# A change to a kernel

A Trainium2 kernel in raw Bass. Each change is traced through the code before it is run; then its result is given, and at the end why.

## The inputs

The reference program's inputs, by name, type and shape:

~~~text
x: float32 [50000, 256]
src: int32 [12500]
dst: int32 [12500]
edge_attr_256: float32 [12500, 256]
L0_gnn_W1: float32 [256, 512]
L0_gnn_b1: float32 [512]
L0_gnn_bn_gamma: float32 [512]
L0_gnn_bn_beta: float32 [512]
L0_gnn_W2: float32 [512, 256]
L0_gnn_b2: float32 [256]
L0_gnn_ln_w: float32 [256]
L0_gnn_ln_b: float32 [256]
L0_gnn_gn_w: float32 [256]
L0_gnn_gn_b: float32 [256]
L0_gnn_gn_ms: float32 [256]
L1_gnn_W: float32 [256, 256]
L1_gnn_M: float32 [256, 256]
~~~

## The kernel

This version passes the check below. Parts that the changes do not touch are left out, as marked.

~~~python
import concourse.bass as bass
from concourse import mybir
from contextlib import ExitStack
import math
FP32 = mybir.dt.float32
FP32R = mybir.dt.float32r
I32 = mybir.dt.int32
ALU = mybir.AluOpType
ACT = mybir.ActivationFunctionType
NODES, CH, HID, EDGES = 50000, 256, 512, 12500
P = 128
T = 4
GC = P * T
WHOLE = NODES // GC
NG = WHOLE + 1
# ... lines 16 to 18 left out
KC = CH // P
HC = HID // P
EP = P - 1
ET = -(-EDGES // EP)
# ... lines 23 to 37 left out
def is_int(k):
    return isinstance(k, int)
def inside(at, n):
    return not is_int(at[0]) or 0 <= at[0] < n
def after(eng, sem, count):
    if not is_int(count) or count > 0:
        eng.wait_ge(sem, count)
def group_shape(k):
    return (LAST, T) if is_int(k) and k == NG - 1 else (P, T)
# ... lines 47 to 49 left out
def group_rows(table, k):
    return table[bass.ds(k * GC, columns(k)), :].rearrange("(p t) c -> p t c", t=T)
def group_block(table, k):
    return table[k] if is_int(k) else table[bass.ds(k, 1)].rearrange("a p b n -> (a p) b n")
def xh_part(block):
    return block[:, 0, :].rearrange("p (t c) -> p t c", t=T)
# ... lines 56 to 69 left out
GU, EU = 6, 6
EH = EU // 2
AHEAD = 9
LAST_IDS = 10
def mixed_rounds(eng, group, edge, group_flush, edge_flush):
    def one_round(i):
        for u in range(GU):
            group(back((i * GU + u, u, i, GU), -AHEAD))
            edge((i * EU + u, u, i, EU))
    full = NG // GU
# ... lines 80 to 85 left out
    left = [("g", k) for k in range(full * GU + AHEAD, NG + group_flush)]
    tiles = [("e", t) for t in range(full * EU, ET + edge_flush)]
    for j in range(max(len(left), len(tiles))):
        for kind, k in left[j:j + 1] + tiles[j:j + 1]:
            if kind == "g":
                group((k, k % GU, k // GU, GU))
            else:
                edge((k, k % EU, k // EU, EU))
def gnn_kernel(nc, x, src, dst, edge_attr, W1, b1, bn_gamma, bn_beta, W2, b2, ln_w, ln_b,
# ... lines 95 to 105 left out
    with ExitStack() as ctx:
# ... lines 107 to 118 left out
        bank = [ctx.enter_context(nc.psum_tensor(f"bank{i}", [P, 512], FP32)) for i in range(2)]
# ... lines 120 to 123 left out
        eps = sb("eps", [P, 1])
        W1s = sb("W1s", [P, KC, HID])
        W2s = sb("W2s", [P, HC, CH])
        W1h = sb("W1h", [P, KC, HID], FP32R, scope=weights, side="right")
        W1l = sb("W1l", [P, KC, HID], FP32R, scope=weights, side="right")
        W2h = sb("W2h", [P, HC, CH], FP32R, scope=weights, side="right")
        W2l = sb("W2l", [P, HC, CH], FP32R, scope=weights, side="right")
# ... lines 131 to 142 left out
        mh = sb("mh", [P, 2])
# ... lines 144 to 188 left out
        x_in = [sem(f"x_in{s}") for s in range(GU)]
# ... lines 190 to 195 left out
        gram_done = sem("gram_done")
# ... lines 197 to 214 left out
        q_done = sem("q_done")
        corr_done = sem("corr_done")
        ones_made = sem("ones_made")
        index_made = sem("index_made")
        spots_made = sem("spots_made")
        spot_parts = sem("spot_parts")
        split_loaded = sem("split_loaded")
        split_done = sem("split_done")
# ... lines 223 to 225 left out
        with ExitStack() as scope:
            xr = sb("xr", [P, GU, T, CH], scope=scope)
# ... lines 228 to 261 left out
            st6 = sb("st6", [P, GU, T, 6], scope=scope)
            mv = sb("mv", [P, GU, T, 2], scope=scope)
            sd = sb("sd", [P, GU, T], scope=scope)
# ... lines 265 to 279 left out
        def turn_over(pe, target, times):
            for _ in range(times):
                pe.matmul(target, ident[:], W1s[:, 0, :], start=True, stop=True)
# ... lines 283 to 292 left out
        sums_made = sem("sums_made")
        NU = 4
        AU = 2
        KEPT = 2 * NU
        MOST = NG - 7
        kept = ctx.enter_context(ExitStack())
        xy_kept = sb("xy_kept", [P, KEPT, 2, T * CH], scope=kept)
        def stays(k):
            return is_int(k) and k < KEPT
# ... lines 302 to 311 left out
        blocks = W2s[:].rearrange("p a b -> p (a b)")
        staged = [WM[:].rearrange("p a b c -> p (a b c)"), W1s[:].rearrange("p a b -> p (a b)")]
        x2_in = [sem(f"x2_in{s}") for s in range(NU)]
# ... lines 315 to 342 left out
        with ExitStack() as scope, nc.Block() as block:
# ... lines 344 to 356 left out
            def xbuf(k):
                return xh_part(xy_kept[:, k, :, :]) if stays(k) else xr2[:, k % NU, :, :]
            def ybuf(k):
                return y_part(xy_kept[:, k, :, :]) if stays(k) else yr[:, k % AU, :, :]
# ... lines 361 to 367 left out
            def _(sp):
                def group(at):
                    if not inside(at, NG):
                        return
                    k = at[0]
                    s, _ = ring(at, GU)
                    p, n = group_shape(k)
                    after(sp, h_done, k - GU + 1)
                    sp.dma_start(xr[0:p, s, 0:n, :], group_rows(x, k)).then_inc(x_in[s], 16)
                def edge(at):
                    if inside(at, ET):
                        t = at[0]
                        s, _ = ring(at, EU)
                        after(sp, msg_done, t - EU + 1)
                        n = EREST if is_int(t) and t == ET - 1 else EP
                        lead = 0 if is_int(t) and t == 0 else 1
                        here = bass.ds(t * EP - lead, n + lead)
                        sp.dma_start(e_ea[1 - lead:1 + n, s, :], edge_attr[here, :],
                                     cond=unsorted_sp < 1).then_inc(ea_in[s], 16)
                        sp.dma_start(e_ea[1 - lead:1 + n, s, :], sorted_attr[here, :],
                                     cond=unsorted_sp > 0).then_inc(ea_in[s], 16)
                        sp.dma_start(e_bc[:, s, :], dst_columns(t)).then_inc(ea_in[s], 16)
                    at = back(at, 8)
                    if inside(at, ET):
                        t = at[0]
                        s, _ = ring(at, EU)
                        sp.wait_ge(tot_kept, t + 1)
                        sp.dma_start(sum_table[bass.ds(t * P, P), :], e_tot[:, s, 0:CH]).then_inc(sum_out[s], 16)
                sp.wait_ge(pads, 1)
                full = EP * (ET - 1)
                for tile, table, shift in ((dst_rows, dst, 0), (src_rows, src, 0)):
                    sp.dma_start(tile[0:ET - 1, 1:P],
                                 table[shift:shift + full].rearrange("(t p) -> t p", p=EP)).then_inc(idx_loaded, 16)
                    sp.dma_start(tile[ET - 1:ET, 1:1 + EREST - shift],
                                 table[full + shift:EDGES].rearrange("(a p) -> a p", a=1)).then_inc(idx_loaded, 16)
                group((0, 0, 0, GU))
                sp.wait_ge(no_rows_made, 1)
                sp.dma_start(id_table.rearrange("(p t) a -> p (t a)", t=COLS), no_rows[:]).then_inc(ids_clear, 16)
                for k in range(1, 4):
                    group((k, k, 0, GU))
# ... lines 408 to 411 left out
                    for tile, table, shift in ((src_rows, sorted_src, 0), (dst_rows, sorted_dst, 0),
                                               (next_rows, sorted_dst, 1)):
                        sp.dma_start(tile[0:ET - 1, 1:P], table[shift:shift + full, :].rearrange(
                            "(t p) a -> t (p a)", p=EP)).then_inc(rows_again, 16)
                        sp.dma_start(tile[ET - 1:ET, 1:1 + EREST - shift], table[full + shift:EDGES, :].rearrange(
                            "(a p) b -> a (p b)", a=1)).then_inc(rows_again, 16)
                    sp.wait_ge(rows_again, 96)
                sp.wait_ge(rows_float, 1)
                sp.dma_start(dst_table.rearrange("(t p) -> t p", p=P), dst_rows[:]).then_inc(dst_out, 16)
                for k in range(4, GU):
                    group((k, k, 0, GU))
                sp.dma_start(W1s[:], W1.rearrange("(k p) n -> p k n", p=P)).then_inc(split_loaded, 16)
                sp.dma_start(W2s[:], W2.rearrange("(k p) n -> p k n", p=P)).then_inc(split_loaded, 16)
                sp.wait_ge(dst_out, 16)
                sp.wait_ge(index_made, 1)
                for k in range(GU, AHEAD):
                    group((k, k % GU, k // GU, GU))
                mixed_rounds(sp, group, edge, 0, 8)
                def load_turned(k):
                    if not exists(k) or by_tensor(k):
                        return
                    if k == 3:
                        sp.wait_ge(q_made, 1)
                    sp.wait_ge(ht_out[k % 2], 16 * QUADS * exchanges(k))
                    after(sp, tl_kept, k - 1)
                    sp.dma_start(staged[k % 2], ht_table[k % 2].rearrange("b p c q n -> (b p) (c q n)")
                                 ).then_inc(ht_in[k % 2], 16)
                def load_rows(k):
                    if not exists(k):
                        return
                    p, n = group_shape(k)
                    if k < KEPT + NU:
                        after(sp, h2n_done, k - NU + 1)
                    else:
                        sp.wait_ge(xh_out[k % NU], 16 * (k // NU - KEPT // NU))
                    sp.dma_start(xbuf(k)[0:p, 0:n, :], group_rows(x, k)).then_inc(x2_in[k % NU], 16)
                def store_rows(k):
# ... lines 449 to 452 left out
                    sp.dma_start(xh_part(group_block(xy_table, k))[0:p, 0:n, :],
# ... lines 454 to 464 left out
                    sp.wait_ge(blocks_made, blocks_until(k))
                    after(sp, ht_in[k % 2], 16 * (exchanges(k) - 1))
                    for q in range(QUADS):
                        sp.dma_start(ht_table[k % 2, :, :, :, q, :].rearrange("b p c n -> p c b n"),
                                     blocks[q * SQ:(q + 1) * SQ, :].rearrange("p (c b n) -> p c b n", c=KC, b=QUADS)
                                     ).then_inc(ht_out[k % 2], 16)
                def clear_slots(t):
                    if not 0 <= t < ET:
                        return
                    if t == 0:
                        sp.wait_ge(blank_made, 1)
                    sp.dma_start(x1d_table[t * P:(t + 1) * P, :], blank[:]).then_inc(slots_clear, 16)
                sp.wait_ge(gram_done, NG)
                for k in range(3):
                    load_rows(k)
                sp.wait_ge(ids_clear, 16)
                sp.wait_ge(ids_set, 1)
                sp.dma_start(ids[:, 0:COLS], id_table.rearrange("(p t) a -> p (t a)", t=COLS)).then_inc(ids_in, 16)
                sp.wait_ge(corr_done, ET)
                for s in range(EU):
                    sp.wait_ge(sum_out[s], 16 * (-(-(ET - s) // EU)))
                for k in range(-2, NG + 3):
                    load_turned(k + 2)
                    load_rows(k + 5)
                    store_rows(k + 2)
                    store_y(k - 2)
                    clear_slots(k - 1)
# ... lines 492 to 498 left out
            def _(pool):
# ... lines 500 to 530 left out
                with pool.If(pool.value_load(unsorted[0:1, 0:1], min_val=0, max_val=1) > 0):
# ... lines 532 to 548 left out
                    def move(t, n):
                        if not is_int(t) or t > 0:
# ... lines 551 to 609 left out
            def _(act):
                def group(at):
                    one = back(at, 1)
                    if inside(one, NG):
                        k = one[0]
                        s, _ = ring(one, GU)
                        p, n = group_shape(k)
                        act.wait_ge(var_done, k + 1)
                        after(act, rc_done, k - GU + 1)
                        act.activation(sd[0:p, s, 0:n], mv[0:p, s, 0:n, 1], ACT.Sqrt,
                                       bias=eps[0:p, :]).then_inc(sd_done, 1)
                    two = back(at, 2)
                    if inside(two, NG):
                        k = two[0]
                        s, _ = ring(two, GU)
                        h, _ = ring(two, GH)
                        p, n = group_shape(k)
                        act.wait_ge(nb_done, k + 1)
                        after(act, gram_done, k - GH + 1)
                        for j in range(n):
                            last = act.activation(hr[0:p, h, j, 0:CH], xr[0:p, s, j, :], ACT.Relu,
                                                  bias=nmr[0:p, bass.ds(k * T + j, 1)],
                                                  scale=rstd[0:p, bass.ds(k * T + j, 1)])
                        last.then_inc(h_done, 1)
# ... lines 634 to 641 left out
                def edge(at):
                    if is_int(at[0]) and at[0] == 4:
# ... lines 644 to 655 left out
                    if inside(one, ET):
# ... lines 657 to 660 left out
                        act.activation(esd[:, s, :], emv[:, s, :, 1], ACT.Sqrt,
                                       bias=eps[:]).then_inc(esd_done, 1)
                    two = back(at, 2)
                    if inside(two, ET):
# ... lines 665 to 667 left out
                        after(act, tot_made, t - EU + 1)
                        after(act, q_done, t - EU + 1)
                        act.activation(e_hs[:, s, :], e_s[:, s, :], ACT.Relu,
                                       bias=enb[:, s, 0:1], scale=er[:, s, 0:1])
                        act.activation(e_hd[:, s, 0:CH], e_d[:, s, :], ACT.Relu,
                                       bias=enb[:, s, 1:2], scale=er[:, s, 1:2]).then_inc(ehn_done, 1)
                act.wait_ge(pads, 1)
                full = EP * (ET - 1)
                act.dma_start(next_rows[0:ET - 1, 1:P],
                              dst[1:1 + full].rearrange("(t p) -> t p", p=EP)).then_inc(idx_loaded, 16)
                act.dma_start(next_rows[ET - 1:ET, 1:EREST],
                              dst[full + 1:EDGES].rearrange("(a p) -> a p", a=1)).then_inc(idx_loaded, 16)
                act.wait_ge(consts, 1)
                for k in range(AHEAD):
                    group((k, k % GU, k // GU, GU))
                row = 0
                for v, n in ((b1, 4), (bn_gamma, 4), (bn_beta, 4), (b2, 2), (ln_w, 2), (ln_b, 2),
                             (gn_w, 2), (gn_b, 2), (gn_ms, 2)):
                    act.dma_start(vec_rows[row:row + n, :], v.rearrange("(t p) -> t p", p=P)).then_inc(vec_loaded, 16)
                    row += n
                mixed_rounds(act, group, edge, 2, 5)
                def norm(k):
                    if not exists(k):
                        return []
                    p, n = group_shape(k)
                    def piece(j):
                        if j == 0:
                            act.wait_ge(x2_in[k % NU], 16 * (k // NU + 1))
                            after(act, h2_done, k - AU + 1)
                            after(act, xh2_done, k - AU + 1)
                        one = act.activation(hr2[0:p, k % AU, j, :], xbuf(k)[0:p, j, :], ACT.Relu,
                                             bias=nmr[0:p, k * T + j:k * T + j + 1],
# ... lines 700 to 703 left out
                def hidden(k, m):
# ... lines 705 to 709 left out
                    act.activation(r32[:, m, 0:n], z_ps[m][:, 0:n], ACT.Relu, bias=bnC[:, m:m + 1],
# ... lines 711 to 718 left out
                def keep_y(k):
# ... lines 720 to 727 left out
                    for c in range(KC):
                        last = act.activation(ybuf(k)[:, c, 0:n], y_ps[s][c][:, 0:n], ACT.Identity,
                                              bias=b2v[:, c:c + 1])
# ... lines 731 to 755 left out
                def step(k):
                    keep_y(k - 2)
                    pieces = norm(k + 3)
                    hidden(k, 0)
                    high(k, 0)
                    keep_high(k + 1)
                    for piece in pieces[0:2]:
                        piece()
                    hidden(k, 1)
                    for piece in pieces[2:4]:
                        piece()
                    hidden(k, 2)
                    high(k, 2)
                    hidden(k, 3)
                act.wait_ge(sums_made, 1)
                for c in range(KC):
                    act.activation(Dm[:, c * CH:(c + 1) * CH], B[c][:, 0:CH], ACT.Copy, scale=1.0 / N)
                    act.activation(sums[:, 2 + c:3 + c], B[c][:, CH:CH + 1], ACT.Copy, scale=1.0 / N)
                act.activation(sums[:, 0:1], G[:, CH:CH + 1], ACT.Copy, scale=1.0 / N)
                act.activation(sums[:, 1:2], G[:, CH + 1 + P:CH + 2 + P], ACT.Copy,
                               scale=1.0 / N).then_inc(d_copied, 1)
                for k in range(2):
                    for piece in norm(k):
                        piece()
                act.wait_ge(var_made, 1)
                act.activation(small[:, 4, :], small[:, 3, :], ACT.Sqrt, bias=eps[:]).then_inc(sdev_made, 1)
                keep_high(0)
                act.wait_ge(bn_ready, 1)
# ... lines 784 to 787 left out
            def _(dve):
                def group(at):
                    if inside(at, NG):
                        k = at[0]
                        s, used = ring(at, GU)
                        p, n = group_shape(k)
                        dve.wait_ge(x_in[s], 16 * (used + 1))
                        for j in range(n):
                            last = dve.bn_stats(st6[0:p, s, j, :], xr[0:p, s, j, :])
                        last.then_inc(st_done, 1)
                    two = back(at, 2)
                    if inside(two, NG):
                        k = two[0]
                        s, _ = ring(two, GU)
                        p, n = group_shape(k)
                        dve.wait_ge(sd_done, k + 1)
                        dve.reciprocal(rstd[0:p, bass.ds(k * T, n)], sd[0:p, s, 0:n]).then_inc(rc_done, 1)
                    one = back(at, 1)
                    if inside(one, NG):
                        k = one[0]
                        s, _ = ring(one, GU)
                        p, n = group_shape(k)
                        after(dve, sd_done, k - GU + 1)
                        dve.wait_ge(st_done, k + 1)
                        dve.nop(nofuse=True)
                        for j in range(n):
                            last = dve.bn_aggr(mv[0:p, s, j, :], st6[0:p, s, j, :])
                        last.then_inc(var_done, 1)
                    if inside(two, NG):
                        k = two[0]
                        s, _ = ring(two, GU)
                        p, n = group_shape(k)
                        dve.wait_ge(rc_done, k + 1)
                        dve.scalar_tensor_tensor(out=nmr[0:p, bass.ds(k * T, n)], in0=mv[0:p, s, 0:n, 0],
                                                 scalar=-1.0, in1=rstd[0:p, bass.ds(k * T, n)],
                                                 op0=ALU.mult, op1=ALU.mult).then_inc(nb_done, 1)
                def edge(at):
# ... lines 825 to 853 left out
                    if inside(three, ET):
# ... lines 855 to 858 left out
                        dve.tensor_tensor(e_hs[:, s, :], e_hs[:, s, :], e_ea[:, s, :],
                                          ALU.add).then_inc(eadd_done, 1)
# ... lines 861 to 877 left out
                    if inside(six, ET):
# ... lines 879 to 882 left out
                        dve.scalar_tensor_tensor(out=e_q[:, s, 0:CH + 1], in0=e_tot[:, s, 0:CH + 1],
                                                 scalar=once_last[:, bass.ds(t, 1)], in1=e_hd[:, s, 0:CH + 1], op0=ALU.mult,
                                                 op1=ALU.add).then_inc(q_done, 1)
# ... lines 886 to 891 left out
                dve.memset(eps[:], EPS)
# ... lines 893 to 899 left out
                group((0, 0, 0, GU))
# ... lines 901 to 905 left out
                with dve.If(dve.value_load(unsorted[0:1, 0:1], min_val=0, max_val=1) > 0):
# ... lines 907 to 909 left out
                    for c in range(SC):
                        dve.tensor_scalar(edge_no[:, c, :], edge_id[:, 0:ST], float(c * CW), None, ALU.subtract)
                    dve.tensor_copy(order_f[:], order_i[:]).then_inc(keys_made, 1)
                    dve.wait_ge(keys_made, 1)
                    for c in range(SC):
# ... lines 915 to 920 left out
                        with dve.Fori(0, ST) as t:
                            done = c * ST * 3 + t * 3
                            dve.scalar_tensor_tensor(out=apart[:], in0=keys[:], scalar=key[:, bass.ds(t, 1)],
                                                     in1=order_f[:], op0=ALU.subtract,
                                                     op1=ALU.add).then_inc(steps_made, 1)
# ... lines 926 to 931 left out
                            dve.wait_ge(steps_made, done + 3)
                    for c in range(1, SC):
                        dve.tensor_tensor(counts[:, 0, :], counts[:, 0, :], counts[:, c, :],
                                          ALU.add).then_inc(steps_made, 1)
                        dve.wait_ge(steps_made, SC * ST * 3 + c)
                    dve.tensor_copy(place[:, :, 0], counts[:, 0, :]).then_inc(places_made, 1)
                    dve.wait_ge(rows_again, 96)
                dve.tensor_copy(dst_rows[:, 0:1], dst_rows[:, P - 1:P])
                dve.tensor_copy(next_rows[:, 0:1], dst_rows[:, P - 1:P]).then_inc(ends_made, 1)
                dve.wait_ge(ends_made, 1)
                dve.tensor_copy(rows_f[:, 0, :], src_rows[:])
                dve.tensor_copy(rows_f[:, 1, :], dst_rows[:])
                dve.tensor_copy(rows_f[:, 2, :], next_rows[:]).then_inc(rows_float, 1)
                group((1, 1, 0, GU))
                dve.wait_ge(turned, 1)
                dve.tensor_copy(src_f[:], pair[1][:, 0, 0:ET])
                dve.tensor_copy(dst_f[:], pair[1][:, 0, P:P + ET])
                dve.tensor_copy(next_f[:], pair[1][:, 0, 2 * P:2 * P + ET])
                dve.memset(prev_last[:, 0:1], -1.0)
                dve.tensor_copy(prev_last[:, 1:ET], pair[1][:, 1, 0:ET - 1]).then_inc(idx_chain, 1)
                dve.wait_ge(idx_chain, 1)
                dve.tensor_copy(index[:, :, 0], src_f[:])
                dve.tensor_copy(index[:, :, 1], dst_f[:]).then_inc(pairs_made, 1)
                dve.tensor_tensor(last_of[:], dst_f[:], next_f[:], ALU.not_equal).then_inc(idx_chain, 1)
                dve.tensor_copy(carry_key[:], dst_f[:])
                dve.tensor_copy(own_key[:], dst_f[:]).then_inc(idx_chain, 1)
                dve.wait_ge(idx_chain, 3)
                dve.tensor_copy(carry_key[0:1, :], prev_last[0:1, :])
                dve.memset(own_key[0:1, :], -1.0)
                dve.tensor_scalar(key_tmp[:], last_of[:], -float(NO_ROW), float(NO_ROW), ALU.mult,
                                  ALU.add).then_inc(idx_chain, 1)
                dve.wait_ge(idx_chain, 4)
                dve.tensor_tensor(key_tmp[:], key_tmp[:], dst_f[:], ALU.add).then_inc(idx_chain, 1)
                dve.wait_ge(idx_chain, 5)
                dve.tensor_copy(index[:, :, 2], key_tmp[:])
                dve.wait_ge(pool_consts, 1)
                dve.tensor_copy(index[:, :, 3], edge_id[:])
                dve.tensor_scalar(real_edge[:], dst_f[:], float(NODES), 2.0, ALU.is_lt, ALU.mult).then_inc(idx_chain, 1)
                dve.wait_ge(idx_chain, 6)
                dve.memset(er_factor[:, :, 0], 1.0)
                dve.tensor_tensor(er_factor[:, :, 1], last_of[:], real_edge[:], ALU.mult)
                dve.scalar_tensor_tensor(out=once_last[:], in0=last_of[:], scalar=0.5, in1=real_edge[:],
                                         op0=ALU.mult, op1=ALU.mult).then_inc(index_made, 1)
                dve.wait_ge(index_made, 1)
                node = index[:, :, 2]
                dve.tensor_scalar(parts[:, 0, :], node, 2, P - 1, ALU.logical_shift_right, ALU.bitwise_and)
                dve.tensor_scalar(parts[:, 1, :], node, 9, 2, ALU.logical_shift_right, ALU.logical_shift_left)
                dve.tensor_scalar(parts[:, 2, :], node, T - 1, None, ALU.bitwise_and)
                dve.tensor_scalar(parts[:, 3, :], node, 16, 16, ALU.logical_shift_right,
                                  ALU.logical_shift_left).then_inc(spot_parts, 1)
                dve.wait_ge(spot_parts, 1)
                dve.scalar_tensor_tensor(out=parts[:, 0, :], in0=parts[:, 0, :], scalar=float(COLS),
                                         in1=parts[:, 1, :], op0=ALU.mult, op1=ALU.add)
                dve.tensor_tensor(parts[:, 2, :], parts[:, 2, :], parts[:, 3, :], ALU.add).then_inc(spot_parts, 1)
                dve.wait_ge(spot_parts, 2)
                dve.tensor_tensor(spot[:], parts[:, 0, :], parts[:, 2, :], ALU.add).then_inc(spots_made, 1)
                for k in range(2, GU):
                    group((k, k, 0, GU))
                dve.wait_ge(split_loaded, 32)
                dve.tensor_copy(W1h[:], W1s[:])
                dve.tensor_copy(W2h[:], W2s[:]).then_inc(split_done, 1)
                dve.wait_ge(split_done, 1)
                dve.tensor_tensor(W1l[:], W1s[:], W1h[:].bitcast(FP32), ALU.subtract)
                dve.tensor_tensor(W2l[:], W2s[:], W2h[:].bitcast(FP32), ALU.subtract)
                dve.wait_ge(index_made, 1)
                for k in range(GU, AHEAD):
                    group((k, k % GU, k // GU, GU))
                mixed_rounds(dve, group, edge, 2, 6)
                dve.wait_ge(vec_turned, 1)
                dve.tensor_copy(vec[:], pair[2][:, 0, 0:24])
                def add(k):
                    if not exists(k):
                        return
                    s = k % AU
                    p, n = group_shape(k)
                    dve.wait_ge(h2n_done, k + 1)
                    dve.wait_ge(a2_in[s], 16 * T * (k // AU) + 16 * n)
                    dve.tensor_tensor(ar[0:p, s, 0:n, :], ar[0:p, s, 0:n, :], hr2[0:p, s, 0:n, :],
                                      ALU.add).then_inc(h2_done, 1)
                def residual(k):
# ... lines 1012 to 1015 left out
                    dve.tensor_tensor(xbuf(k)[0:p, 0:n, :], xbuf(k)[0:p, 0:n, :], hr2[0:p, k % AU, 0:n, :],
                                      ALU.add).then_inc(xh2_done, 1)
# ... lines 1018 to 1025 left out
                def keep_low(k):
# ... lines 1027 to 1030 left out
                    for c in range(KC):
                        last = dve.tensor_tensor(nodes_of(tL[:, k % 2, c, 0:n], k), turned_part(k, c, n),
                                                 nodes_of(tH[:, k % 2, c, 0:n].bitcast(FP32), k), ALU.subtract)
# ... lines 1034 to 1055 left out
                def low(k, m):
# ... lines 1057 to 1064 left out
                    dve.tensor_tensor(rL[:, k % 2, m, 0:n], r32[:, m, 0:n], rH[:, k % 2, m, 0:n].bitcast(FP32),
                                      ALU.subtract).then_inc(rl_kept, 1)
                def first_step():
                    keep_low(0)
                    add(1)
# ... lines 1070 to 1075 left out
                    add(2)
# ... lines 1077 to 1080 left out
                    add(3)
                    turn_blocks(3)
                    residual(3)
                def step(k):
# ... lines 1085 to 1090 left out
                    add(k + 3)
# ... lines 1092 to 1097 left out
                count = [0]
                def link(ins):
                    count[0] += 1
                    ins.then_inc(c0, 1)
                    dve.wait_ge(c0, count[0])
                dve.wait_ge(d_copied, 1)
                for o, g, f in ((0, 0, 1.0), (P, P, 2.0), (3 * P, CH + 1, 1.0)):
                    dve.scalar_tensor_tensor(out=Dm[:, o:o + P], in0=G[:, g:g + P], scalar=f / N,
                                             in1=Dm[:, o:o + P], op0=ALU.mult, op1=ALU.add)
                for j in range(2):
                    last = dve.scalar_tensor_tensor(out=mh[:, j:j + 1], in0=sums[:, 2 + j:3 + j], scalar=1.0,
                                                    in1=sums[:, j:j + 1], op0=ALU.mult, op1=ALU.add)
                last.then_inc(d_made, 1)
                dve.wait_ge(t_made, 1)
                for j in range(KC):
                    last = dve.tensor_tensor(WT[:, j, :], W1s[:, j, :], pair[0][:, j, :], ALU.mult)
                last.then_inc(wt_made, 1)
                add(0)
                dve.wait_ge(q_made, 1)
                link(dve.tensor_copy(small[:, 0:2, :], pair[1][:, 0, 0:8].rearrange("p (a b) -> p a b", a=2)))
                zq, zm = small[:, 0, :], small[:, 1, :]
                link(dve.tensor_tensor(small[:, 2, :], zm, zm, ALU.mult))
                link(dve.tensor_tensor(small[:, 2, :], zq, small[:, 2, :], ALU.subtract))
                dve.tensor_scalar(small[:, 3, :], small[:, 2, :], 0.0, None, ALU.max).then_inc(var_made, 1)
                link(dve.tensor_tensor(small[:, 5, :], zm, b1v, ALU.add))
                link(dve.tensor_tensor(small[:, 5, :], b1v, small[:, 5, :], ALU.subtract))
                dve.wait_ge(sdev_made, 1)
                link(dve.reciprocal(small[:, 6, :], small[:, 4, :]))
                link(dve.tensor_tensor(bnA[:], small[:, 6, :], gammav, ALU.mult))
                link(dve.tensor_tensor(small[:, 7, :], bnA[:], small[:, 5, :], ALU.mult))
                dve.tensor_tensor(bnC[:], small[:, 7, :], betav, ALU.add).then_inc(bn_ready, 1)
                first_step()
                for k in range(1, NG + 2):
                    step(k)
            @block.tensor
            def _(pe):
                pe.wait_ge(consts, 1)
# ... lines 1135 to 1138 left out
                def add(o, a, b):
                    return pe.matmul(o, a, b, start=False, stop=False, skip_group_check=True)
                def group(at):
                    at = back(at, 3)
                    if not inside(at, NG):
                        return
                    k = at[0]
                    s, _ = ring(at, GH)
                    p, n = group_shape(k)
                    pe.wait_ge(h_done, k + 1)
                    for j in range(n):
                        h = hr[0:p, s, j, 0:CH + 1]
                        add(G[:, 0:CH + 1], h[:, 0:P], h)
                        last = add(G[:, CH + 1:CH + 2 + P], h[:, P:CH], h[:, P:CH + 1])
                    last.then_inc(gram_done, 1)
                def edge(at):
                    seven = back(at, 7)
                    if inside(seven, ET):
# ... lines 1157 to 1160 left out
                        add(B[0][:, 0:CH + 1], e_tot[:, s, 0:P], q)
                        add(B[1][:, 0:CH + 1], e_tot[:, s, P:CH], q).then_inc(corr_done, 1)
# ... lines 1163 to 1178 left out
                for k in range(AHEAD):
                    group((k, k % GU, k // GU, GU))
                mixed_rounds(pe, group, edge, 3, 7)
# ... lines 1182 to 1186 left out
                last.then_inc(sums_made, 1)
# ... lines 1188 to 1201 left out
                def hidden(k, m):
# ... lines 1203 to 1208 left out
                    parts = [(w, t, c) for w, t in ((W1h, tH), (W1l, tH), (W1h, tL)) for c in range(KC)]
# ... lines 1210 to 1213 left out
                def output(k, m):
# ... lines 1215 to 1222 left out
                    for c in range(KC):
                        for i, (w, t) in enumerate(((W2h, rH), (W2l, rH), (W2h, rL))):
                            last = pe.matmul(y_ps[k % 2][c][:, 0:n], w[:, m, c * P:(c + 1) * P], t[:, k % 2, m, 0:n],
                                             start=m == 0 and i == 0, stop=m == HC - 1 and i == 2)
                    if m == HC - 1:
                        last.then_inc(y_made, 1)
                def step(k):
                    for m in range(HC):
                        hidden(k, m)
                        if m == 0:
                            turn(k + 1)
                        output(k - 1, m)
                pe.wait_ge(d_made, 1)
                for o in range(KC):
                    for l in range(KC):
                        last = pe.matmul(pair[0][:, o, :], Dm[:, l * CH + o * P:l * CH + o * P + P],
                                         W1s[:, l, :], start=l == 0, stop=l == KC - 1)
                last.then_inc(t_made, 1)
                for m in range(HC):
                    for l in range(KC):
                        pe.matmul(pair[1][:, 0, 4 + m:5 + m], W1s[:, l, m * P:m * P + P], mh[:, l:l + 1],
                                  start=l == 0, stop=l == KC - 1)
                pe.wait_ge(wt_made, 1)
                for m in range(HC):
                    for l in range(KC):
                        last = pe.matmul(pair[1][:, 0, m:m + 1], WT[:, l, m * P:m * P + P], ones[:],
# ... lines 1249 to 1318 left out
        def source_rows(t):
            s = t % XS
            return xy_kept[:, s // 8, s % 8 // 4, s % 4 * CH:(s % 4 + 1) * CH]
# ... lines 1322 to 1325 left out
        with ExitStack() as scope, nc.Block() as block:
# ... lines 1327 to 1360 left out
            def e_sT(s, c):
                room = (W1s, W2s)[s // 4][:].rearrange("p a b -> p (a b)")
# ... lines 1363 to 1365 left out
            def xy_slot(s):
                return xy_kept[:, s, :, :] if s < KEPT else xyr[:, s - KEPT, :, :]
            def after_load(eng, k, s, used):
                if not stays(k):
                    both = 16 if is_int(k) and k == NG - 1 else 0
                    eng.wait_ge(xy_in[s], 16 * (used + 1 - skipped(s)) + both)
            @block.sync
            def _(sp):
                def load(at):
# ... lines 1375 to 1380 left out
                    if not (is_int(k) and k < RL):
# ... lines 1382 to 1384 left out
                    if is_int(k) and k == NG - 1:
                        sp.dma_start(xh_part(xy_slot(s))[0:p, 0:n, :], xh_part(here)[0:p, 0:n, :]).then_inc(xy_in[s], 16)
# ... lines 1387 to 1389 left out
                def step(at):
                    two = back(at, 2)
                    if inside(two, NG):
# ... lines 1393 to 1396 left out
                        sp.dma_start(group_rows(x1_table, k), x1r[0:p, s, 0:n, :]).then_inc(x1_out[s], 16)
                    ahead = back(at, -LEAD)
                    if not is_int(ahead[0]) or ahead[0] >= RL:
                        load(ahead)
                    late = back(at, 8)
                    if inside(late, NG):
# ... lines 1403 to 1406 left out
                        sp.dma_start(group_rows(out, k), orr[0:p, s, 0:n, :]).then_inc(o_out[s], 16)
# ... lines 1408 to 1442 left out
            def _(pool):
                def set_slots(r, part):
                    first = r * UW + part * RU
                    if is_int(r) and first >= NG:
# ... lines 1447 to 1501 left out
            def _(act):
                def step(at):
                    if inside(at, NG):
# ... lines 1505 to 1511 left out
                        for c in range(KC):
                            last = act.activation(gr[:, f, c, 0:m], y[:, c, 0:m], ACT.Relu,
                                                  bias=gnQ[:, c:c + 1], scale=gnP[:, c:c + 1])
                        last.then_inc(g_done, 1)
                    three = back(at, 3)
                    if inside(three, NG):
# ... lines 1518 to 1522 left out
                        act.activation(sd[0:p, s, 0:n], mv[0:p, s, 0:n, 1], ACT.Sqrt,
                                       bias=eps[0:p, :]).then_inc(sd3_done, 1)
# ... lines 1525 to 1535 left out
                    if inside(four, NG):
# ... lines 1537 to 1542 left out
                        for j in range(n):
                            last = act.activation(h1r[0:p, f, j, :], x1r[0:p, s, j, :], ACT.Relu,
                                                  bias=n3[0:p, s, j:j + 1], scale=r3[0:p, s, j:j + 1])
                        last.then_inc(h1_done, 1)
                act.wait_ge(v1_made, 1)
                act.activation(row[4], row[3], ACT.Sqrt, bias=eps[:]).then_inc(s1_made, 1)
                act.wait_ge(v2_made, 1)
                act.activation(row[10], row[9], ACT.Sqrt, bias=eps[:]).then_inc(s2_made, 1)
                act.wait_ge(gn_ready, 1)
                def edge_step(at):
                    one = back(at, 1)
                    if inside(one, ET):
# ... lines 1555 to 1558 left out
                        act.activation(esd[:, s, :], emv[:, s, :, 1], ACT.Sqrt, bias=eps[:]).then_inc(sd4_done, 1)
# ... lines 1560 to 1568 left out
                    if inside(two, ET):
# ... lines 1570 to 1575 left out
                        act.activation(e_hs[:, h, :], source_rows(t), ACT.Relu,
                                       bias=enb[:, s, 0:1], scale=er[:, s, 0:1])
                        act.activation(e_hd[:, h, :], e_d[:, s, :], ACT.Relu,
                                       bias=enb[:, s, 1:2], scale=er[:, s, 1:2]).then_inc(hn4_done, 1)
# ... lines 1580 to 1589 left out
            def _(dve):
                def step(at):
                    one = back(at, 1)
                    if inside(one, NG):
# ... lines 1594 to 1598 left out
                        xh = xh_part(xy_slot(s))
# ... lines 1600 to 1604 left out
                        dve.tensor_tensor(flat(x1r[:, b, :, :], p, n), flat(xh, p, n),
                                          flat(pair[0][:, :, :], p, n), ALU.add).then_inc(x1_done, 1)
# ... lines 1607 to 1643 left out
                    if inside(seven, NG):
# ... lines 1645 to 1650 left out
                        dve.scalar_tensor_tensor(out=flat(orr[:, s, :, :], p, n), in0=flat(u_pair(k)[:, :, :], p, n),
                                                 scalar=0.0, in1=flat(x1r[:, b, :, :], p, n),
                                                 op0=ALU.max, op1=ALU.add).then_inc(o_done, 1)
# ... lines 1654 to 1663 left out
                link(dve.tensor_tensor(row[13], y_parts[:, :, 0, 0], y_parts[:, :, 1, 0], ALU.subtract))
                dve.scalar_tensor_tensor(out=E, in0=row[13], scalar=early, in1=y_parts[:, :, 1, 0],
                                         op0=ALU.mult, op1=ALU.add).then_inc(mu_in, 1)
# ... lines 1667 to 1669 left out
                link(dve.scalar_tensor_tensor(out=row[14], in0=y_parts[:, :, 1, 1], scalar=1 - early, in1=row[14],
                                              op0=ALU.mult, op1=ALU.add))
                link(dve.tensor_tensor(V, row[14], row[13], ALU.add))
# ... lines 1673 to 1675 left out
                link(dve.tensor_tensor(row[0], E, row[15], ALU.subtract))
                link(dve.tensor_tensor(row[1], row[0], row[0], ALU.mult))
                dve.tensor_tensor(row[2], row[1], V, ALU.add).then_inc(vg_in, 1)
# ... lines 1679 to 1684 left out
                link(dve.tensor_tensor(row[6], row[6], lnbv, ALU.add))
                link(dve.tensor_tensor(row[7], row[6], gnmsv, ALU.mult))
                link(dve.tensor_tensor(row[8], row[6], row[7], ALU.subtract))
# ... lines 1688 to 1690 left out
                dve.tensor_tensor(row[9], row[9], row[8], ALU.add).then_inc(v2_made, 1)
                link(dve.tensor_tensor(row[11], row[15], row[5], ALU.mult))
                link(dve.tensor_tensor(row[11], lnbv, row[11], ALU.subtract))
                link(dve.tensor_tensor(row[11], row[11], row[7], ALU.subtract))
# ... lines 1695 to 1699 left out
                dve.tensor_tensor(gnQ[:], row[11], gnbv, ALU.add).then_inc(gn_ready, 1)
                def edge_step(at):
# ... lines 1702 to 1739 left out
                    if inside(four, ET):
# ... lines 1741 to 1747 left out
                        for c in range(KC):
                            before = ones[:] if is_int(t) and t == 0 else e_sT(prev, c)[:, 0:1]
                            last = dve.scalar_tensor_tensor(out=e_sT(s, c), in0=e_go[:, s, :], scalar=before,
                                                            in1=sT_ps[ring(four, 2)[0]][:, c * P:(c + 1) * P],
                                                            op0=ALU.mult, op1=ALU.add)
                        last.then_inc(sum4_kept, 1)
                    six = back(at, 6)
                    if inside(six, ET):
# ... lines 1756 to 1759 left out
                        dve.scalar_tensor_tensor(out=e_o[:, s, :], in0=u_ps[ring(six, 2)[0]], scalar=0.0, in1=e_d[:, s, :],
                                                 op0=ALU.max, op1=ALU.add).then_inc(o4_done, 1)
# ... lines 1762 to 1773 left out
            def _(pe):
                def step(at):
                    if inside(at, NG):
# ... lines 1777 to 1786 left out
                        if is_int(k) and k < 6:
# ... lines 1788 to 1801 left out
                    if inside(six, NG):
# ... lines 1803 to 1805 left out
                        if is_int(k) and k == 0:
# ... lines 1807 to 1885 left out
~~~

## The check

Each version is built for the chip and then run in the instruction-level simulator with its race detector on. The run must end, and the outputs must be finite and agree with the reference within bounds. A version can fail by a data race, a semaphore race, a deadlock, NaN or inf, wrong values, a read of memory that it has not written, or a refusal by the build. The simulator fills memory that was never written with NaN and refuses most reads of bytes that still belong to an earlier tile. The race detector takes semaphore waits and drains, with what follows from them, as order. Queue order serves between TensorE's matmuls and transposes, except in the row-tile case below; on another engine it does not order a compute instruction's write after an earlier compute instruction's read, whatever the distance. It also counts as data races, when nothing orders them, two engines on one PSUM bank and 32-partition quadrant, reads included; two matmuls from different row tiles of one tiling mode into one bank and quadrant; and two Pool instructions in which different Q7 cores both read or both write the same 16 partitions, the cores being counted from each operand's start partition. A wait on an engine's compute instruction covers its earlier compute instructions. Most reads of SBUF or PSUM bytes last written under another tensor's name are refused, padding included.

## Change 1, to the kernel above

~~~diff
--- before.py
+++ after.py
@@ -767,7 +767,7 @@
                     hidden(k, 2)
                     high(k, 2)
                     hidden(k, 3)
-                act.wait_ge(sums_made, 1)
+                pass
                 for c in range(KC):
                     act.activation(Dm[:, c * CH:(c + 1) * CH], B[c][:, 0:CH], ACT.Copy, scale=1.0 / N)
                     act.activation(sums[:, 2 + c:3 + c], B[c][:, CH:CH + 1], ACT.Copy, scale=1.0 / N)
~~~

### Trace

1. The diff has one hunk. In the scalar engine's body of the first printed Block, after `mixed_rounds(act, group, edge, 2, 5)` and the helper definitions, `act.wait_ge(sums_made, 1)` becomes `pass`. The instructions behind it read PSUM `B[0]`, `B[1]` and `G`, write SBUF `Dm` and `sums`, and end with `.then_inc(d_copied, 1)`. No shape, index, increment or other wait changes.

2. Sizes. `GC` = 512, `WHOLE` = 97, so `NG` = 98. `EP` = 127 and 98*127 = 12446, so `ET` = 99. `full = NG // GU` = 16 rounds.

3. Writers of the PSUM operands. TensorE `group` does `add(G[:, 0:CH + 1], ...)` and `add(G[:, CH + 1:CH + 2 + P], ...)`, then increments `gram_done`, for k = 0..97. TensorE `edge` does `add(B[0][:, 0:CH + 1], e_tot..., q)` and `add(B[1]...)`, then increments `corr_done`, for t = 0..98 at a lag of seven. After `mixed_rounds(pe, group, edge, 3, 7)` come lines 1182 to 1186, left out, then `last.then_inc(sums_made, 1)`. The removed wait was ScalarE's direct acquisition of that end.

4. First trips: could the reads run before anything was written? ScalarE still passes through all its rounds. Its group 0 waits for `nb_done` 1, and the edge part waits on `tot_made` and `q_done` for reused slots. The banks have therefore received many additions by the time the copies issue, so the question is the tail and not the beginning.

5. Middle trip, t = 50. ScalarE does `after(act, q_done, 45)` and `after(act, tot_made, 45)`. These come from the producers of `q` and the totals, before the `corr_done` matmul of the same tile. A `q_done` value says that `e_q` is ready for TensorE, not that `B` has been updated.

6. Last edge trips. For ScalarE the remaining tiles are `range(96, 99 + 5)`, so its last call is at 103. Its printed wait for tile 98 is `q_done` >= 93, at call 100. TensorE's remaining tiles are `range(96, 106)`, and its correction for tile 98 happens at call 105. That tile's `e_q` comes from VectorE stage six, at call 104. Thus the last additions to `B[0]` and `B[1]` lie behind events later than any printed ScalarE wait before the copy.

7. Last group trips. For k = 97 ScalarE waits `nb_done` 98 and `gram_done` 97 - GH + 1, writes `hr`, and increments `h_done` to 98. TensorE then waits `pe.wait_ge(h_done, k + 1)` and adds into `G`. That matmul follows ScalarE's own instruction. No printed ScalarE wait on `gram_done` itself reaches 98 before the copies of `G[:, CH:CH + 1]` and `G[:, CH + 1 + P:CH + 2 + P]`.

8. Does some other line before the copies close it? SP has `sp.wait_ge(gram_done, NG)` and `sp.wait_ge(corr_done, ET)`, but ScalarE meets SP's later loads through `x2_in` inside `norm`, issued after `d_copied`. The `var_made` and `bn_ready` waits also come later. ScalarE lines 634 to 641 and 644 to 655 are left out. The calls there end at 103, and they are not guessed at.

9. Does hardware order supply it? The Trainium skill's PSUM page says that TensorE writing and ScalarE reading one bank and quadrant together raise a collision, and that the banks must be guarded by semaphore. The engines are independent queues, so ScalarE's reads of `B[c][:, 0:CH]` over all 128 partitions have nothing to hold them behind TensorE's remaining matmuls.

10. Downstream: VectorE's `dve.wait_ge(d_copied, 1)` precedes its reads of `G[:, g:g + P]`. Its order behind the last `G` matmul came through ScalarE's wait, so a second unordered PSUM access appears unless an unseen line covers it. `Dm` would also hold partial sums if the copies ran early, changing the batch-norm variance and so the values.

11. Hang or semaphore race? Removing a wait adds no blocking edge, and the `sums_made` increment stays legal with nobody waiting. All operands were legal before and are unchanged.

12. Weighing: the unordered ScalarE reads of `B` and `G` against TensorE's last accumulations are the first fault, independent of timing for a detector based on waits. Wrong sums would be a consequence met later. The forecast is a data race on the PSUM banks of `B`, with `G` close behind.

Verdict before the run: it fails with a data race (chance of passing: 3 in 100).

### Result

The version failed with a data race.

~~~text
PsumBankConflict: PSUM bank conflict (core 0): Activation READ(bank1) and the earlier PE WRITE(bank1) both use PSUM bank 1, partitions 0-31, and nothing orders them: the earlier instruction is PE instruction #1086 and engine Activation is only synchronized with PE instructions through #1083.
Prior Instruction I-14708 :  PE Matmult wait:S[q_done]>=98 out=[dt.float32@bank1_set:[[512, 128], [1, 257]]] in=[dt.float32@e_q_set+272:[[1632, 128], [1, 257]], dt.float32@e_tot_set+272:[[1632, 128], [1, 128]]] start_tensor_calc=False stop_tensor_calc=False tile_size=(128, 128) tile_position=(0, 0) 
Current Instruction I-6258 : ACT Activation out=[dt.float32@r32_set:[[2048, 128], [1, 256]]] in=[dt.float32@bank1_set:[[512, 128], [1, 256]], 0, 0.00002, 0] func=ActivationFunctionType.Copy 
~~~

## Why change 1 failed

Another version passed the same check. Against the failing version (the hunks that bear on the fault; 10 others are left out):

~~~diff
--- before.py
+++ after.py
@@ -767,7 +769,7 @@
                     hidden(k, 2)
                     high(k, 2)
                     hidden(k, 3)
-                pass
+                act.wait_ge(sums_made, 1)
                 for c in range(KC):
                     act.activation(Dm[:, c * CH:(c + 1) * CH], B[c][:, 0:CH], ACT.Copy, scale=1.0 / N)
                     act.activation(sums[:, 2 + c:3 + c], B[c][:, CH:CH + 1], ACT.Copy, scale=1.0 / N)
~~~

The cause is `pass` in place of `act.wait_ge(sums_made, 1)`. ScalarE then goes straight from its rounds to `act.activation(Dm[:, c * CH:(c + 1) * CH], B[c][:, 0:CH], ACT.Copy, scale=1.0 / N)`.

The earlier instruction in the message waits `q_done>=98`, reads `e_q_set+272` (slot 1, as 1632/6 = 272 and 97 % 6 = 1) and takes `e_tot` from the slot's start. It is `add(B[0][:, 0:CH + 1], e_tot[:, s, 0:P], q)` for t = 97, so B[0] is bank1. It is PE #1086, and Activation is ordered only through #1083. ScalarE's last printed wait on `q_done` is 98-6+1 = 93, and `q_done` is raised by VectorE before that matmul.

The repair puts back `act.wait_ge(sums_made, 1)`. TensorE raises it on `last` after `mixed_rounds(pe, group, edge, 3, 7)`, and by the check's rule a wait on an engine's compute instruction covers its earlier compute instructions. This is a real cure.

The rule about one bank and quadrant comes from the check and the message. The Trainium skill's PSUM page states that ScalarE reading while TensorE writes there raises PSUM_COLLISION and mostly spoils the read. A chip would be harmed when the accesses overlap, and an early copy would take a partial sum even without overlap (not run).

The trace in hindsight. The forecast was right. Steps 6 and 9 decided it: ScalarE's last edge call is 103 and its last printed `q_done` wait is 93, while TensorE's final correction is at call 105, with nothing else to order the read. The recount (`NG` 98, `ET` 99, calls 103, 104 and 105) agrees. The result settles the doubt of step 8: the left-out ScalarE lines order it only through #1083. Step 11's remark that nobody waits on `sums_made` rests on printed lines only. The fault on `G` in steps 7 and 10 was not reported, so it is not run; the passing version has the restored wait, ahead of the `G` reads as well.

To carry over. When a wait between TensorE's accumulation and another engine's PSUM read is removed, compare the last value of every remaining wait with the final matmul into that bank; a semaphore raised by the operand's producer does not cover the matmul.
